# A change to a kernel

A Trainium2 kernel in Tile. Each change is traced through the code before it is run; then its result is given, and at the end why.

## The inputs

From the reference program:

~~~python
kernel_name = 'mk_flamingo_gated_d2_seqx_r4_0fbf85'
~~~

The reference program's inputs, by name, type and shape:

~~~text
x: float32 [4, 512, 256]
ctx_1024: float32 [4, 512, 256]
g_xattn: float32 [2]
g_ffn: float32 [2]
L0_xattn_Wq: float32 [256, 256]
L0_xattn_bq: float32 [256]
L0_xattn_Wk: float32 [256, 256]
L0_xattn_bk: float32 [256]
L0_xattn_Wv: float32 [256, 256]
L0_xattn_bv: float32 [256]
L0_xattn_Wo: float32 [256, 256]
L0_xattn_bo: float32 [256]
L0_ffn_W1: float32 [1024, 256]
L0_ffn_b1: float32 [1024]
L0_ffn_W2: float32 [256, 1024]
L0_ffn_b2: float32 [256]
L1_xattn_Wq: float32 [256, 256]
L1_xattn_Wk: float32 [256, 256]
L1_xattn_Wv: float32 [256, 256]
L1_ffn_W_router: float32 [256, 4]
L1_ffn_W1: float32 [4, 256, 1024]
L1_ffn_b1: float32 [4, 1024]
L1_ffn_Wo: float32 [1024, 256]
L1_ffn_bo: float32 [256]
L1_ffn_ln_gamma: float32 [256]
L1_ffn_ln_beta: float32 [256]
~~~

## The kernel

This version passes the check below. Lines that stand in the diff are not repeated here, as marked.

~~~python
from contextlib import ExitStack
import numpy as np
import concourse.bass as bass
import concourse.tile as tile
from concourse import mybir
from concourse.bass import ts
from concourse.masks import make_identity
from concourse._compat import with_exitstack
F32 = mybir.dt.float32
AF = mybir.ActivationFunctionType
# ... lines 11 to 396 stand in the diff
    i = {name: np.asarray(v) for name, v in inputs.items()}
# ... lines 398 to 417 stand in the diff
                i["L1_ffn_bo"], i["L1_ffn_ln_gamma"], i["L1_ffn_ln_beta"],
            ]
        ),
        "gates": np.concatenate([i["g_xattn"], i["g_ffn"]]),
        "w10": i["L0_ffn_W1"].T,
        "b10": i["L0_ffn_b1"].reshape(NF, P).T,
        "w20": i["L0_ffn_W2"].T,
        "wr": i["L1_ffn_W_router"],
        "w1e": i["L1_ffn_W1"],
        "b1e": i["L1_ffn_b1"],
        "wo1": i["L1_ffn_Wo"],
    }
    nc = _bacc.Bacc("TRN2", target_bir_lowering=False, num_devices=1)
    arrays, aps = {}, {}
    for name, v in a.items():
        arrays[f"in_{name}_dram"] = np.ascontiguousarray(v)
        aps[name] = nc.dram_tensor(f"in_{name}_dram", v.shape, F32, kind="ExternalInput").ap()
    out = nc.dram_tensor("out_dram", (B, S, D), F32, kind="ExternalOutput").ap()
    with tile.TileContext(nc) as tc:
        flamingo_kernel(tc, aps, out)
    r = _run(nc, [arrays], core_ids=[0])
    return r.results[0]["out_dram"]
~~~

## The check

Each version is built for the chip and then run in the instruction-level simulator with its race detector on. The run must end, and the outputs must be finite and agree with the reference within bounds. A version can fail by a data race, a semaphore race, a deadlock, NaN or inf, wrong values, a read of memory that it has not written, or a refusal by the build. The simulator fills memory that was never written with NaN and refuses most reads of bytes that still belong to an earlier tile. Tile gives a tile its slot at its first write; tiles of one tag take their slots in the order in which the code first writes them, while other ready work may be reordered; a deadlock over slots is found when the kernel is built.

## Change 1, to the kernel above

~~~diff
--- before.py
+++ after.py
@@ -11,386 +11,558 @@
 ALU = mybir.AluOpType
 AX = mybir.AxisListType
 PSUM = bass.MemoryType.PSUM
+ET = mybir.EngineType
 P = 128
 B, S, D = 4, 512, 256
 H, DK = 16, 16
 NT = S // P
 NC = D // P
-NG, HG = 4, 4
+HG = 4
 HP = 32
 VW = DK + 1
 FF, NF = 1024, 8
 NE = 4
 SCALE = 1.0 / np.sqrt(DK)
 DECAY = 0.1
-LAG = 3
+AHEAD = 5
+SPARE = (DK, 0)
 @with_exitstack
 def flamingo_kernel(ctx: ExitStack, tc: tile.TileContext, t: dict, out: bass.AP):
     nc = tc.nc
+    ctx.enter_context(
+        tc.manual_schedule(engines={ET.PE, ET.DVE, ET.Activation, ET.Pool})
+    )
     const = ctx.enter_context(tc.tile_pool(name="const", bufs=1))
     wts = ctx.enter_context(tc.tile_pool(name="wts", bufs=1))
-    act = ctx.enter_context(tc.tile_pool(name="act", bufs=2))
     sml = ctx.enter_context(tc.tile_pool(name="sml", bufs=4))
-    ps2 = ctx.enter_context(tc.tile_pool(name="ps2", bufs=3, space=PSUM))
-    ps1 = ctx.enter_context(tc.tile_pool(name="ps1", bufs=2, space=PSUM))
-    def pair_psum(name):
-        return ps2.tile([P, 2, 512], F32, tag="pair", name=name)
+    ps = ctx.enter_context(tc.tile_pool(name="ps", bufs=7, space=PSUM))
+    pso = ctx.enter_context(tc.tile_pool(name="pso", bufs=1, space=PSUM))
     def bank_psum(name):
-        return ps1.tile([P, 512], F32, tag="bank", name=name)
+        return ps.tile([P, 512], F32, tag="bank", name=name)
     x = [const.tile([P, NT, D], F32, tag=f"x{b}", name=f"x{b}") for b in range(B)]
     cT = [const.tile([P, NC, S], F32, tag=f"cT{b}", name=f"cT{b}") for b in range(B)]
     def load_batch(b):
         nc.sync.dma_start(out=x[b], in_=t["x"][b].rearrange("(n p) d -> p n d", p=P))
         nc.scalar.dma_start(out=cT[b], in_=t["ctxT"][b].rearrange("(c p) s -> p c s", p=P))
     def load_attn(layer):
-        wq = wts.tile([P, NC, NG * P], F32, tag="wq", name=f"wq{layer}")
-        wk = wts.tile([P, NC, NG * P], F32, tag="wk", name=f"wk{layer}")
-        wv = wts.tile([P, NC, D], F32, tag="wv", name=f"wv{layer}")
-        for w, src in ((wq, "wq"), (wk, "wk"), (wv, "wv")):
+        got = []
+        for src in ("wq", "wk", "wv"):
+            w = const.tile([P, NC, D], F32, tag=f"{src}{layer}", name=f"{src}{layer}")
             nc.sync.dma_start(out=w, in_=t[f"{src}{layer}"].rearrange("(c p) f -> p c f", p=P))
-        return wq, wk, wv
+            got.append(w)
+        return got
     load_batch(0)
-    attn_w = load_attn(0)
-    wo0 = const.tile([P, NC, D], F32, tag="wo0", name="wo0")
-    nc.scalar.dma_start(out=wo0, in_=t["wo0"].rearrange("(c p) f -> p c f", p=P))
-    qkb = const.tile([P, 3, NG], F32, tag="qkb", name="qkb")
-    nc.scalar.dma_start(out=qkb, in_=t["qkb"].rearrange("r p g -> p r g"))
+    attn_w = [load_attn(0)]
+    qkb = const.tile([P, 2, NC], F32, tag="qkb", name="qkb")
+    nc.scalar.dma_start(out=qkb, in_=t["qkb"].rearrange("r p t -> p r t"))
+    half = const.tile([P, 2], F32, tag="half", name="half")
+    nc.scalar.dma_start(out=half, in_=t["half"])
+    ext = const.tile([P, 2, 2, NT], F32, tag="ext", name="ext")
+    nc.scalar.dma_start(out=ext, in_=t["ext"])
     rows = const.tile([P, 6, D], F32, tag="rows", name="rows")
     nc.scalar.dma_start(out=rows, in_=t["rows"].partition_broadcast(P))
     bv0, bo0, b20, bo1, gam1, bet1 = (rows[:, i, :] for i in range(6))
     gates = const.tile([P, 4], F32, tag="gates", name="gates")
     nc.scalar.dma_start(out=gates, in_=t["gates"].partition_broadcast(P))
+    wo0 = const.tile([P, NC, D], F32, tag="wo0", name="wo0")
+    nc.scalar.dma_start(out=wo0, in_=t["wo0"].rearrange("(c p) f -> p c f", p=P))
     b10 = const.tile([P, NF], F32, tag="b10", name="b10")
     nc.scalar.dma_start(out=b10, in_=t["b10"])
     for b in range(1, B):
         load_batch(b)
-    w1q = wts.tile([P, NC, FF], F32, tag="w1", name="w1q")
+    wff = wts.tile([P, 4 * FF], F32, tag="wff", name="wff")
+    w1q = wff[:, 0 : 2 * FF].rearrange("p (c f) -> p c f", c=NC)
+    w2q = wff[:, 2 * FF : 4 * FF].rearrange("p (c f) -> p c f", c=NF)
     nc.sync.dma_start(out=w1q, in_=t["w10"].rearrange("(c p) f -> p c f", p=P))
-    w2q = wts.tile([P, NF, D], F32, tag="w2", name="w2q")
     nc.sync.dma_start(out=w2q, in_=t["w20"].rearrange("(c p) f -> p c f", p=P))
+    attn_w.append(load_attn(1))
     wr = const.tile([P, NC, NE], F32, tag="wr", name="wr")
     nc.scalar.dma_start(out=wr, in_=t["wr"].rearrange("(c p) e -> p c e", p=P))
     b1e = const.tile([NE, FF], F32, tag="b1e", name="b1e")
     nc.scalar.dma_start(out=b1e, in_=t["b1e"])
+    wo1 = const.tile([P, NF, D], F32, tag="wo1", name="wo1")
+    nc.sync.dma_start(out=wo1, in_=t["wo1"].rearrange("(c p) f -> p c f", p=P))
     ident = const.tile([P, P], F32, tag="ident", name="ident")
     make_identity(nc, ident)
     ones = const.tile([P, P], F32, tag="ones", name="ones")
     nc.gpsimd.memset(ones, 1.0)
-    eps = const.tile([P, 2], F32, tag="eps", name="eps")
-    nc.gpsimd.memset(eps[:, 0:1], 1e-5)
-    nc.gpsimd.memset(eps[:, 1:2], 1e-12)
+    power = const.tile([P, NT], F32, tag="power", name="power")
+    nc.gpsimd.memset(power, -0.5)
     pick = const.tile([NE, NE, P], F32, tag="pick", name="pick")
     for e in range(NE):
         nc.vector.tensor_copy(pick[:, e, :], ident[:NE, e : e + 1].to_broadcast([NE, P]))
     order = const.tile([P, NT, NE], F32, tag="order", name="order")
     for e in range(NE):
         nc.gpsimd.memset(order[:, :, e : e + 1], float(NE - e))
-    dec = const.tile([P, S + (NT - 1) * P], F32, tag="dec", name="dec")
+    tg = const.tile([P, 4], F32, tag="tg", name="tg")
+    nc.scalar.activation(tg, gates, AF.Tanh)
+    gx0, gx1, gf0, gf1 = (tg[:, i : i + 1] for i in range(4))
+    dec = const.tile([P, P], F32, tag="dec", name="dec")
     nc.gpsimd.iota(
-        dec, pattern=[[1, S + (NT - 1) * P]], base=-(NT - 1) * P, channel_multiplier=-1,
-        allow_small_or_imprecise_dtypes=True,
+        dec, pattern=[[1, P]], base=0, channel_multiplier=-1, allow_small_or_imprecise_dtypes=True
     )
     nc.scalar.activation(dec, dec, AF.Abs)
     nc.scalar.activation(dec, dec, AF.Exp, scale=-DECAY)
+    for row, g in ((bo0, gx0), (b20, gf0), (gam1, gf1), (bet1, gf1)):
+        nc.vector.tensor_scalar_mul(row, row, g)
+    att = tc.tile_pool(name="att", bufs=2)
+    act = att.__enter__()
+    kpos = act.tile([P, S], F32, tag="p", name="kpos", bufs=5)
+    nc.gpsimd.iota(
+        kpos, pattern=[[1, S]], base=0, channel_multiplier=0, allow_small_or_imprecise_dtypes=True
+    )
+    bqk = const.tile([P, 2, NC, 2], F32, tag="bqk", name="bqk")
+    for i in range(2):
+        for e in range(2):
+            nc.vector.tensor_scalar_mul(bqk[:, i, :, e], qkb[:, i, :], half[:, e : e + 1])
+    kext = []
+    for tt in range(NC):
+        kext.append([])
+        for e in range(2):
+            kx = act.tile([P, S], F32, tag=f"kx{tt}{e}", name=f"kx{tt}{e}", bufs=1)
+            beta = sml.tile([P, NT], F32, tag="beta", name=f"beta{tt}{e}")
+            nc.vector.tensor_scalar(beta, ext[:, e, 1, :], bqk[:, 1, tt, e : e + 1], None, ALU.add)
+            for kt in range(NT):
+                nc.vector.tensor_scalar(
+                    kx[:, ts(kt, P)], kpos[:, ts(kt, P)], ext[:, e, 0, kt : kt + 1],
+                    beta[:, kt : kt + 1], ALU.mult, ALU.add,
+                )
+            kext[tt].append(kx)
+    kone = const.tile([P, 2], F32, tag="kone", name="kone")
+    nc.gpsimd.memset(kone, 1.0)
+    nc.vector.tensor_tensor(kone, kone, half, ALU.subtract)
     VC = H * VW + HP - VW
     v_sb = []
     for i in range(2):
-        v = const.tile([P, NT, VC + 1], F32, tag=f"v{i}", name=f"v{i}")
+        v = act.tile([P, NT, VC + 1], F32, tag=f"v{i}", name=f"v{i}", bufs=1)
         nc.gpsimd.memset(v, 0.0)
         vh = v[:, :, 0 : H * VW].rearrange("p n (h w) -> p n h w", w=VW)
         for n in range(NT):
             nc.gpsimd.memset(vh[:, n, :, DK : DK + 1], 1.0)
         v_sb.append((v, vh))
+    tok = sml.tile([P, NT], F32, tag="tokpos", name="tokpos", bufs=1)
+    nc.gpsimd.iota(
+        tok, pattern=[[-P, NT]], base=0, channel_multiplier=-1, allow_small_or_imprecise_dtypes=True
+    )
     m_sb = []
-    for i in range(2):
-        m = const.tile([P, NT, HG, HP], F32, tag=f"m{i}", name=f"m{i}")
-        nc.gpsimd.memset(m, 0.0)
-        m_sb.append(m)
-    tg = const.tile([P, 4], F32, tag="tg", name="tg")
-    nc.scalar.activation(tg, gates, AF.Tanh)
-    gx0, gx1, gf0, gf1 = (tg[:, i : i + 1] for i in range(4))
-    for row, g in ((bo0, gx0), (b20, gf0), (gam1, gf1), (bet1, gf1)):
-        nc.vector.tensor_scalar_mul(row, row, g)
-    def quantize(w, name):
-        flat = w.rearrange("p a b -> p (a b)")
+    for layer in range(2):
+        m_sb.append([])
+        for e in range(2):
+            m = act.tile([P, NT, HG, HP], F32, tag=f"m{layer}{e}", name=f"m{layer}{e}", bufs=1)
+            nc.gpsimd.memset(m, 0.0)
+            if layer == 0:
+                for n in range(NT):
+                    r = SPARE[e] + 1 + n
+                    nc.gpsimd.memset(m[:, n, :, r : r + 1], -1.0)
+                    nc.vector.tensor_copy(
+                        m[:, n, :, r + NT : r + NT + 1],
+                        tok[:, n : n + 1].unsqueeze(1).to_broadcast([P, HG, 1]),
+                    )
+            m_sb[layer].append(m)
+    def quantize(flat, name):
+        thr = sml.tile([P, 2], F32, tag="qthr", name=f"qthr_{name}")
         part = sml.tile([P, 1], F32, tag="qpart", name=f"qpart_{name}")
-        nc.vector.tensor_reduce(part, flat, AX.X, ALU.add, apply_absolute_value=True)
-        tot = bank_psum(f"qtot_{name}")
-        nc.tensor.matmul(tot[:, 0:1], lhsT=ones, rhs=part, start=True, stop=True)
-        thr = sml.tile([P, 2], F32, tag="qthr", name=f"qthr_{name}")
-        mean = sml.tile([P, 1], F32, tag="qmean", name=f"qmean_{name}")
-        nc.vector.tensor_scalar(mean, tot[:, 0:1], 1.0 / (D * FF), 1e-5, ALU.mult, ALU.add)
-        nc.vector.tensor_scalar(thr[:, 0:1], mean, 0.5, None, ALU.mult)
-        nc.vector.tensor_scalar(thr[:, 1:2], mean, -0.5, None, ALU.mult)
-        for i in range(4):
-            piece = flat[:, ts(i, 512)]
-            neg = act.tile([P, 512], F32, tag="q2", name=f"neg_{name}{i}")
-            nc.vector.tensor_scalar(neg, piece, thr[:, 1:2], None, ALU.is_lt)
-            nc.vector.scalar_tensor_tensor(piece, piece, thr[:, 0:1], neg, ALU.is_gt, ALU.subtract)
-    def layernorm(src, dst, which, name):
+        def total():
+            nc.vector.tensor_reduce(part, flat, AX.X, ALU.add, apply_absolute_value=True)
+        def limits():
+            tot = bank_psum(f"qtot_{name}")
+            nc.tensor.matmul(tot[:, 0:1], lhsT=ones, rhs=part, start=True, stop=True)
+            mean = sml.tile([P, 1], F32, tag="qmean", name=f"qmean_{name}")
+            nc.vector.tensor_scalar(mean, tot[:, 0:1], 1.0 / (D * FF), 1e-5, ALU.mult, ALU.add)
+            nc.vector.tensor_scalar(thr[:, 0:1], mean, 0.5, None, ALU.mult)
+            nc.vector.tensor_scalar(thr[:, 1:2], mean, -0.5, None, ALU.mult)
+        def piece(i):
+            def run():
+                w = flat[:, ts(i, 512)]
+                neg = act.tile([P, 512], F32, tag="neg", name=f"neg_{name}{i}", bufs=1)
+                nc.vector.tensor_scalar(neg, w, thr[:, 1:2], None, ALU.is_lt)
+                nc.vector.scalar_tensor_tensor(w, w, thr[:, 0:1], neg, ALU.is_gt, ALU.subtract)
+            return run
+        return [total, limits, *(piece(i) for i in range(4))]
+    def layernorm(src, dst, eps, name):
         mv = sml.tile([P, NT, 2], F32, tag="mv", name=f"mv_{name}")
         for n in range(NT):
             st = sml.tile([P, 6], F32, tag="st", name=f"st_{name}{n}")
             nc.vector.bn_stats(st, src[:, n, :])
             nc.vector.bn_aggr(mv[:, n, :], st)
+        var = sml.tile([P, NT], F32, tag="var", name=f"var_{name}")
+        nc.gpsimd.tensor_scalar(var, mv[:, :, 1], eps, None, ALU.add)
         rstd = sml.tile([P, NT], F32, tag="rstd", name=f"rstd_{name}")
-        nc.scalar.activation(rstd, mv[:, :, 1], AF.Sqrt, bias=eps[:, which : which + 1])
-        nc.vector.reciprocal(rstd, rstd)
+        nc.gpsimd.tensor_tensor(rstd, var, power, ALU.pow)
+        fix = sml.tile([P, NT], F32, tag="fix", name=f"fix_{name}")
+        nc.gpsimd.tensor_tensor(fix, rstd, rstd, ALU.mult)
+        nc.gpsimd.tensor_tensor(fix, fix, var, ALU.mult)
+        nc.gpsimd.tensor_scalar(fix, fix, -0.5, 1.5, ALU.mult, ALU.add)
+        nc.gpsimd.tensor_tensor(rstd, rstd, fix, ALU.mult)
         for n in range(NT):
-            nc.vector.tensor_scalar(
+            nc.gpsimd.tensor_scalar(
                 dst[:, n, :], src[:, n, :], mv[:, n, 0:1], rstd[:, n : n + 1], ALU.subtract, ALU.mult
             )
-    def transposed(src, name):
-        dst = act.tile([P, NC, S], F32, tag="xT", name=f"xT_{name}")
-        for c in range(NC):
-            pt = bank_psum(f"pt_{name}{c}")
-            for n in range(NT):
-                nc.tensor.transpose(pt[:, ts(n, P)], src[:, n, ts(c, P)], ident)
-            nc.scalar.copy(dst[:, c, :], pt)
-        return dst
-    def normed(b, name):
-        xn = act.tile([P, NT, D], F32, tag="tok", name=f"xn_{name}", bufs=3)
-        layernorm(x[b], xn, 0, name)
-        return xn, transposed(xn, name)
-    def project_v(layer, b, wv):
-        v, vh = v_sb[b % 2]
-        for n2 in range(NT // 2):
-            pv = pair_psum(f"pv{layer}_{b}{n2}")
-            for i in range(2):
-                n = 2 * n2 + i
-                for c in range(NC):
-                    nc.tensor.matmul(
-                        pv[:, i, :D], lhsT=cT[b][:, c, ts(n, P)], rhs=wv[:, c, :],
-                        start=(c == 0), stop=(c == NC - 1),
-                    )
-                to = vh[:, n, :, 0:DK]
-                of = pv[:, i, :D].rearrange("p (h d) -> p h d", d=DK)
-                if layer == 0:
-                    nc.vector.tensor_tensor(to, of, bv0.rearrange("p (h d) -> p h d", d=DK), ALU.add)
-                else:
-                    nc.vector.tensor_scalar(to, of, 0.0, None, ALU.max)
-        return v
-    def attn_first(layer, b, g, xT, wq, wk):
-        nm = f"{layer}_{b}{g}"
-        pqk = pair_psum(f"pqk{nm}")
-        for i, (w, src) in enumerate(((wq, xT), (wk, cT[b]))):
-            for c in range(NC):
-                nc.tensor.matmul(
-                    pqk[:, i, :], lhsT=w[:, c, ts(g, P)], rhs=src[:, c, :],
-                    start=(c == 0), stop=(c == NC - 1),
-                )
-        q = act.tile([P, S], F32, tag="q", name=f"q{nm}")
-        k = act.tile([P, S], F32, tag="k", name=f"k{nm}")
-        if layer == 0:
-            nc.scalar.activation(q, pqk[:, 0, :], AF.Identity, bias=qkb[:, 0, g : g + 1])
-            nc.scalar.activation(k, pqk[:, 1, :], AF.Identity, bias=qkb[:, 1, g : g + 1])
-        else:
-            nc.scalar.activation(q, pqk[:, 0, :], AF.Relu)
-            nc.scalar.activation(k, pqk[:, 1, :], AF.Relu, bias=qkb[:, 2, g : g + 1])
-        m = m_sb[g % 2]
+    def transposed(src, dst, c, name):
+        pt = bank_psum(f"pt_{name}{c}")
         for n in range(NT):
-            for h2 in range(HG // 2):
-                psc = pair_psum(f"pm{nm}{n}{h2}")
-                for i in range(2):
-                    r = (2 * h2 + i) * HP
-                    nc.tensor.matmul(
-                        psc[:, i, :], lhsT=q[r : r + DK, ts(n, P)], rhs=k[r : r + DK, :],
-                        start=True, stop=True,
-                    )
-                nc.vector.tensor_reduce(m[:, n, 2 * h2 : 2 * h2 + 2, DK], psc, AX.X, ALU.max)
-        pm = bank_psum(f"pmT{nm}")
-        for n in range(NT):
-            nc.tensor.transpose(pm[:, ts(n, P)], m[:, n].rearrange("p h w -> p (h w)"), ident)
-        q2 = act.tile([P, S], F32, tag="q2", name=f"q2{nm}")
-        nc.vector.tensor_tensor(q2, q, pm, ALU.subtract)
-        return q2, k
-    def attn_second(layer, b, g, q2, k, v, o):
-        nm = f"{layer}_{b}{g}"
-        po = bank_psum(f"po{nm}")
-        def weighted(kt, h2, p):
-            for i in range(2):
-                j = 2 * h2 + i
-                c0 = (g * HG + j) * VW
-                nc.tensor.matmul(
-                    po[j * HP : (j + 1) * HP, :], lhsT=v[:, kt, c0 : c0 + HP], rhs=p[:, i, :],
-                    start=(kt == 0), stop=(kt == NT - 1),
-                )
-        behind = []
-        for kt in range(NT):
-            for h2 in range(HG // 2):
-                psc = pair_psum(f"psc{nm}{kt}{h2}")
-                for i in range(2):
-                    r = (2 * h2 + i) * HP
-                    nc.tensor.matmul(
-                        psc[:, i, :], lhsT=k[r : r + VW, ts(kt, P)], rhs=q2[r : r + VW, :],
-                        start=True, stop=True,
-                    )
-                p = act.tile([P, 2, S], F32, tag="p", name=f"p{nm}{kt}{h2}", bufs=5)
-                nc.scalar.activation(p, psc, AF.Exp, scale=SCALE)
-                if layer == 0:
-                    d0 = (NT - 1 - kt) * P
-                    d = dec[:, d0 : d0 + S].unsqueeze(1).to_broadcast([P, 2, S])
-                    eng = nc.gpsimd if h2 == 0 else nc.vector
-                    eng.tensor_tensor(p, p, d, ALU.mult)
-                behind.append((kt, h2, p))
-                if len(behind) > LAG:
-                    weighted(*behind.pop(0))
-        for unit in behind:
-            weighted(*unit)
-        oT = act.tile([P, S], F32, tag="oT", name=f"oT{nm}")
-        nc.scalar.copy(oT, po)
-        pn = bank_psum(f"pn{nm}")
-        for n in range(NT):
-            nc.tensor.transpose(pn[:, ts(n, P)], oT[:, ts(n, P)], ident)
-        pn = pn.rearrange("p (n h w) -> p n h w", h=HG, w=HP)
-        rec = sml.tile([P, NT, HG], F32, tag="rec", name=f"rec{nm}")
-        nc.vector.reciprocal(rec, pn[:, :, :, DK])
-        if layer == 1:
-            nc.vector.tensor_scalar_mul(rec, rec, gx1)
-        ov = o[:, :, g * HG * DK : (g + 1) * HG * DK].rearrange("p n (h d) -> p n h d", d=DK)
-        for n in range(NT):
-            nc.vector.tensor_tensor(
-                ov[:, n], pn[:, n, :, 0:DK], rec[:, n].unsqueeze(2).to_broadcast([P, HG, DK]), ALU.mult
-            )
-    def attn_out(layer, b, o):
-        if layer == 1:
-            nc.gpsimd.tensor_tensor(x[b], x[b], o, ALU.add)
-            return
-        oT = transposed(o, f"o{b}")
-        nc.gpsimd.tensor_tensor(x[b], x[b], bo0.unsqueeze(1).to_broadcast([P, NT, D]), ALU.add)
-        residual(b, oT, NC, wo0, gx0, f"wo{b}")
-    def residual(b, aT, chunks, w, g, name):
-        for n2 in range(NT // 2):
-            py = pair_psum(f"py_{name}{n2}")
-            for i in range(2):
+            nc.tensor.transpose(pt[:, ts(n, P)], src[:, n, ts(c, P)], ident)
+        nc.scalar.copy(dst[:, c, :], pt)
+    def residual(b, n2, aT, chunks, w, g, name):
+        py = []
+        def half_of(i):
+            def run():
+                if i == 0:
+                    py.append(bank_psum(f"py_{name}{n2}").rearrange("p (i d) -> p i d", i=2))
                 n = 2 * n2 + i
                 for c in range(chunks):
                     nc.tensor.matmul(
-                        py[:, i, :D], lhsT=aT[:, c, ts(n, P)], rhs=w[:, c, :],
+                        py[0][:, i, :], lhsT=aT[:, c, ts(n, P)], rhs=w[:, c, :],
                         start=(c == 0), stop=(c == chunks - 1),
                     )
-            xs = x[b][:, 2 * n2 : 2 * n2 + 2, :]
-            nc.vector.scalar_tensor_tensor(xs, py[:, :, :D], g, xs, ALU.mult, ALU.add)
-    def attention(layer, weights, meanwhile=()):
-        wq, wk, wv = weights
-        pending, per_b = None, {}
-        for b in range(B):
-            for other in meanwhile[b : b + 1]:
-                other()
-            xT = normed(b, f"a{layer}_{b}")[1]
-            v = project_v(layer, b, wv)
-            o = act.tile([P, NT, D], F32, tag="tok", name=f"o{layer}_{b}", bufs=3)
-            per_b[b] = (v, o)
-            for g in range(NG):
-                got = attn_first(layer, b, g, xT, wq, wk)
-                if pending is not None:
-                    finish(layer, pending, per_b)
-                pending = (b, g, *got)
-        finish(layer, pending, per_b)
-    def finish(layer, pending, per_b):
-        b, g, q2, k = pending
-        v, o = per_b[b]
-        attn_second(layer, b, g, q2, k, v, o)
-        if g == NG - 1:
-            attn_out(layer, b, o)
+                if i == 1:
+                    xs = x[b][:, 2 * n2 : 2 * n2 + 2, :]
+                    nc.vector.scalar_tensor_tensor(xs, py[0], g, xs, ALU.mult, ALU.add)
+            return run
+        return [half_of(0), half_of(1)]
+    groups = [(layer, b, g // 2, g % 2) for layer in range(2) for b in range(B) for g in range(4)]
+    xTs, qs, ks, q2s, pos, os_ = {}, {}, {}, {}, {}, {}
+    ps_exp = {}
+    def prepare(layer, b):
+        nm = f"a{layer}_{b}"
+        st = {}
+        def norm():
+            st["xn"] = act.tile([P, NT, D], F32, tag="xn", name=f"xn_{nm}", bufs=2)
+            layernorm(x[b], st["xn"], 1e-5, nm)
+        def turn(c):
+            def run():
+                if c == 0:
+                    xTs[layer, b] = act.tile([P, NC, S], F32, tag="xT", name=f"xT_{nm}", bufs=3)
+                transposed(st["xn"], xTs[layer, b], c, nm)
+            return run
+        def values(n2):
+            def run():
+                wv = attn_w[layer][2]
+                vh = v_sb[b % 2][1]
+                pv = bank_psum(f"pv{nm}{n2}").rearrange("p (i d) -> p i d", i=2)
+                for i in range(2):
+                    n = 2 * n2 + i
+                    for c in range(NC):
+                        nc.tensor.matmul(
+                            pv[:, i, :], lhsT=cT[b][:, c, ts(n, P)], rhs=wv[:, c, :],
+                            start=(c == 0), stop=(c == NC - 1),
+                        )
+                for i in range(2):
+                    to = vh[:, 2 * n2 + i, :, 0:DK]
+                    of = pv[:, i, :].rearrange("p (h d) -> p h d", d=DK)
+                    if layer == 0:
+                        nc.vector.tensor_tensor(to, of, bv0.rearrange("p (h d) -> p h d", d=DK), ALU.add)
+                    else:
+                        nc.scalar.activation(to, of, AF.Relu)
+            return run
+        return [norm, turn(0), turn(1), values(0), values(1)]
+    def project(layer, b, tt):
+        nm = f"{layer}_{b}{tt}"
+        wq, wk, _ = attn_w[layer]
+        def product(w, src, name):
+            pp = bank_psum(f"{name}{nm}")
+            for c in range(NC):
+                nc.tensor.matmul(
+                    pp, lhsT=w[:, c, ts(tt, P)], rhs=src[:, c, :], start=(c == 0), stop=(c == NC - 1)
+                )
+            return pp
+        def queries():
+            pq = product(wq, xTs[layer, b], "pq")
+            for e in range(2):
+                q = act.tile([P, S], F32, tag="q", name=f"q{nm}{e}", bufs=4)
+                if layer == 0:
+                    nc.scalar.activation(
+                        q, pq, AF.Identity, bias=bqk[:, 0, tt, e : e + 1], scale=half[:, e : e + 1]
+                    )
+                else:
+                    nc.scalar.activation(q, pq, AF.Relu, scale=half[:, e : e + 1])
+                qs[layer, b, tt, e] = q
+        def keys():
+            pk = product(wk, cT[b], "pk")
+            for e in range(2):
+                k = act.tile([P, S], F32, tag="k", name=f"k{nm}{e}", bufs=5)
+                if layer == 0:
+                    nc.vector.scalar_tensor_tensor(
+                        k, pk, half[:, e : e + 1], kext[tt][e], ALU.mult, ALU.add
+                    )
+                else:
+                    nc.scalar.activation(
+                        k, pk, AF.Relu, bias=kone[:, e : e + 1], scale=half[:, e : e + 1]
+                    )
+                ks[layer, b, tt, e] = k
+        return [queries, keys]
+    def score(out_, lhs, rhs, i, n):
+        r = slice(i * HP, (i + 1) * HP)
+        nc.tensor.matmul(out_, lhsT=lhs[r, ts(n, P)], rhs=rhs[r, :], start=True, stop=True)
+    def maxima(v, i):
+        g = groups[v // NT]
+        n = v % NT
+        pm = bank_psum(f"pm{v}{i}")
+        score(pm, qs[g], ks[g], i, n)
+        m = m_sb[g[0]][g[3]]
+        nc.vector.tensor_reduce(m[:, n, i, SPARE[g[3]] : SPARE[g[3]] + 1], pm, AX.X, ALU.max)
+    def shift(s):
+        g = groups[s]
+        m = m_sb[g[0]][g[3]]
+        pm = bank_psum(f"pmT{s}")
+        for n in range(NT):
+            nc.tensor.transpose(pm[:, ts(n, P)], m[:, n].rearrange("p h w -> p (h w)"), ident)
+        q2 = act.tile([P, S], F32, tag="q2", name=f"q2_{s}", bufs=2)
+        nc.vector.tensor_tensor(q2, qs[g], pm, ALU.subtract)
+        q2s[g] = q2
+    def weights(u, pair):
+        g = groups[u // NT]
+        kt = u % NT
+        p = act.tile([P, 2, S], F32, tag="p", name=f"p{u}{pair}", bufs=5)
+        banks = []
+        for i in range(2):
+            psc = bank_psum(f"psc{u}{pair}{i}")
+            score(psc, ks[g], q2s[g], 2 * pair + i, kt)
+            banks.append(psc)
+        for i in range(2):
+            nc.scalar.activation(p[:, i, :], banks[i], AF.Exp, scale=SCALE)
+        if g[0] == 0:
+            d = p[:, :, ts(kt, P)]
+            nc.gpsimd.tensor_tensor(d, d, dec.unsqueeze(1).to_broadcast([P, 2, P]), ALU.mult)
+        ps_exp[u, pair] = p
+    def weighted(u):
+        layer, b, tt, e = groups[u // NT]
+        kt = u % NT
+        if kt == 0:
+            pos[u // NT] = pso.tile([P, S], F32, tag="po", name=f"po{u // NT}")
+        po = pos[u // NT]
+        for i in range(HG):
+            c0 = (8 * tt + 2 * i + e) * VW
+            nc.tensor.matmul(
+                po[i * HP : (i + 1) * HP, :], lhsT=v_sb[b % 2][0][:, kt, c0 : c0 + HP],
+                rhs=ps_exp[u, i // 2][:, i % 2, :], start=(kt == 0), stop=(kt == NT - 1),
+            )
+    def finish(s):
+        layer, b, tt, e = groups[s]
+        st = {}
+        def keep():
+            st["oT"] = act.tile([P, S], F32, tag="oT", name=f"oT{s}", bufs=2)
+            nc.scalar.copy(st["oT"], pos[s])
+        def divide():
+            pn = bank_psum(f"pn{s}")
+            for n in range(NT):
+                nc.tensor.transpose(pn[:, ts(n, P)], st["oT"][:, ts(n, P)], ident)
+            pn = pn.rearrange("p (n h w) -> p n h w", h=HG, w=HP)
+            rec = sml.tile([P, NT, HG], F32, tag="rec", name=f"rec{s}")
+            nc.vector.reciprocal(rec, pn[:, :, :, DK])
+            if layer == 1:
+                nc.vector.tensor_scalar_mul(rec, rec, gx1)
+            if (tt, e) == (0, 0):
+                os_[layer, b] = act.tile([P, NT, D], F32, tag="o", name=f"o{layer}_{b}", bufs=2)
+            ov = os_[layer, b].rearrange("p n (t i e d) -> p n t i e d", t=NC, i=HG, e=2)
+            nc.vector.tensor_tensor(
+                ov[:, :, tt, :, e, :], pn[:, :, :, 0:DK],
+                rec.unsqueeze(3).to_broadcast([P, NT, HG, DK]), ALU.mult,
+            )
+            if layer == 1 and (tt, e) == (1, 1):
+                nc.gpsimd.tensor_tensor(x[b], x[b], os_[layer, b], ALU.add)
+        return keep, divide
     def ffn0(b):
-        xT = normed(b, f"f0_{b}")[1]
-        nc.gpsimd.tensor_tensor(x[b], x[b], b20.unsqueeze(1).to_broadcast([P, NT, D]), ALU.add)
-        h = act.tile([P, NF, S], F32, tag="big", name=f"h{b}")
-        for f2 in range(NF // 2):
-            ph = pair_psum(f"ph{b}{f2}")
-            for i in range(2):
-                f = 2 * f2 + i
+        st = {}
+        def turn_o(c):
+            def run():
+                if c == 0:
+                    st["oT"] = act.tile([P, NC, S], F32, tag="xT", name=f"oTT{b}", bufs=3)
+                    nc.gpsimd.tensor_tensor(
+                        x[b], x[b], bo0.unsqueeze(1).to_broadcast([P, NT, D]), ALU.add
+                    )
+                transposed(os_[0, b], st["oT"], c, f"o{b}")
+            return run
+        def late(k, n2, *args):
+            def run():
+                if (args[-1], n2) not in st:
+                    st[args[-1], n2] = residual(b, n2, st[args[0]], *args[1:])
+                st[args[-1], n2][k]()
+            return run
+        def norm():
+            st["xn"] = act.tile([P, NT, D], F32, tag="xn", name=f"xn_f0_{b}", bufs=2)
+            layernorm(x[b], st["xn"], 1e-5, f"f0_{b}")
+            nc.gpsimd.tensor_tensor(
+                x[b], x[b], b20.unsqueeze(1).to_broadcast([P, NT, D]), ALU.add
+            )
+        def turn(c):
+            def run():
+                if c == 0:
+                    st["xT"] = act.tile([P, NC, S], F32, tag="xT", name=f"xTf0_{b}", bufs=3)
+                transposed(st["xn"], st["xT"], c, f"f0_{b}")
+            return run
+        def hidden(f):
+            def run():
+                if f == 0:
+                    st["h"] = act.tile([P, NF, S], F32, tag="h", name=f"h{b}", bufs=1)
+                ph = bank_psum(f"ph{b}{f}")
                 for c in range(NC):
                     nc.tensor.matmul(
-                        ph[:, i, :], lhsT=w1q[:, c, ts(f, P)], rhs=xT[:, c, :],
+                        ph, lhsT=w1q[:, c, ts(f, P)], rhs=st["xT"][:, c, :],
                         start=(c == 0), stop=(c == NC - 1),
                     )
-                nc.scalar.activation(h[:, f, :], ph[:, i, :], AF.Relu, bias=b10[:, f : f + 1])
-        residual(b, h, NF, w2q, gf0, f"f0{b}")
-    def ffn1(b, w1e, wo1):
-        xn, xT = normed(b, f"f1_{b}")
-        plg = bank_psum(f"plg{b}")[:, 0 : NT * NE].rearrange("p (n e) -> p n e", e=NE)
-        for n in range(NT):
-            for c in range(NC):
-                nc.tensor.matmul(
-                    plg[:, n, :], lhsT=xT[:, c, ts(n, P)], rhs=wr[:, c, :],
-                    start=(c == 0), stop=(c == NC - 1),
-                )
-        top = sml.tile([P, NT], F32, tag="top", name=f"top{b}")
-        nc.vector.tensor_reduce(top, plg, AX.X, ALU.max)
-        oh = sml.tile([P, NT, NE], F32, tag="oh", name=f"oh{b}")
-        nc.vector.tensor_tensor(oh, plg, top.unsqueeze(2).to_broadcast([P, NT, NE]), ALU.is_ge)
-        nc.vector.tensor_tensor(oh, oh, order, ALU.mult)
-        nc.vector.tensor_reduce(top, oh, AX.X, ALU.max)
-        nc.vector.tensor_tensor(oh, oh, top.unsqueeze(2).to_broadcast([P, NT, NE]), ALU.is_equal)
-        poh = bank_psum(f"poh{b}")
-        for n in range(NT):
-            nc.tensor.transpose(poh[:NE, ts(n, P)], oh[:, n, :], ident)
-        ohT = sml.tile([NE, S], F32, tag="ohT", name=f"ohT{b}", bufs=2)
-        nc.scalar.copy(ohT, poh[:NE, :])
-        xm = act.tile([P, NE, NC, S], F32, tag="big", name=f"xm{b}")
-        for e in range(NE):
-            pe = bank_psum(f"pe{b}{e}")
-            nc.tensor.matmul(pe, lhsT=pick[:, e, :], rhs=ohT, start=True, stop=True)
-            for c in range(NC):
-                nc.vector.tensor_tensor(xm[:, e, c, :], xT[:, c, :], pe, ALU.mult)
-        a = act.tile([P, NF, S], F32, tag="big", name=f"a{b}")
-        for f2 in range(NF // 2):
-            ph = pair_psum(f"pg{b}{f2}")
-            for i in range(2):
-                f = 2 * f2 + i
-                for e in range(NE):
-                    for c in range(NC):
-                        nc.tensor.matmul(
-                            ph[:, i, :], lhsT=w1e[:, e, c, ts(f, P)], rhs=xm[:, e, c, :],
-                            start=(e == 0 and c == 0), stop=False,
-                        )
-                nc.tensor.matmul(ph[:, i, :], lhsT=b1e[:, ts(f, P)], rhs=ohT, start=False, stop=True)
-            nc.scalar.activation(a[:, 2 * f2 : 2 * f2 + 2, :], ph, AF.Gelu)
-        nc.gpsimd.tensor_tensor(xn, xn, bo1.unsqueeze(1).to_broadcast([P, NT, D]), ALU.add)
-        y = act.tile([P, NT, D], F32, tag="tok", name=f"y{b}", bufs=3)
+                nc.scalar.activation(st["h"][:, f, :], ph, AF.Relu, bias=b10[:, f : f + 1])
+            return run
+        nothing = lambda: None
+        return [
+            turn_o(0), turn_o(1),
+            *(late(k, n2, "oT", NC, wo0, gx0, f"wo{b}") for n2 in range(2) for k in range(2)),
+            norm, nothing, nothing, nothing,
+            turn(0), turn(1),
+            *(hidden(f) for f in range(NF)),
+            *(late(k, n2, "h", NF, w2q, gf0, f"f0{b}") for n2 in range(2) for k in range(2)),
+        ]
+    n_units = len(groups) * NT
+    places: dict[tuple[int, int], list] = {}
+    def place(jobs, first, last):
+        for k, job in enumerate(jobs):
+            at = int(2 * (first + (k + 0.5) * (last - first) / len(jobs)))
+            places.setdefault((at // 2, at % 2), []).append(job)
+    for s in range(len(groups)):
+        places.setdefault((NT * s - 1, 0), []).append(lambda s=s: shift(s))
+        keep, divide = finish(s)
+        places.setdefault((NT * s + NT, 0), []).append(keep)
+        places.setdefault((NT * s + NT + 1, 0), []).append(divide)
+    for layer in range(2):
+        for b in range(B):
+            first = 4 * NT * (B * layer + b)
+            if first:
+                norm, *rest = prepare(layer, b)
+                place([norm], first - 15, first - 14)
+                place(rest, first - 12, first - 9)
+                place(project(layer, b, 0), first - 8, first - 6)
+            place(project(layer, b, 1), first, first + 2)
+    place(quantize(wff[:, 0 : 2 * FF], "w1"), 4, 10)
+    place(quantize(wff[:, 2 * FF : 4 * FF], "w2"), 10, 16)
+    for b, (first, last) in enumerate(((18, 42), (42, 62), (62, 80), (80, 96))):
+        place(ffn0(b), first, last)
+    for job in prepare(0, 0) + project(0, 0, 0):
+        job()
+    for u in range(-AHEAD, n_units + 2):
+        v = u + AHEAD
+        for pair in range(2):
+            if v < n_units:
+                maxima(v, 2 * pair)
+                maxima(v, 2 * pair + 1)
+            if 0 <= u < n_units:
+                weights(u, 1 - pair)
+            if pair == 0 and 1 <= u <= n_units:
+                weighted(u - 1)
+            for job in places.pop((u, pair), ()):
+                job()
+    assert not places, sorted(places)
+    att.__exit__(None, None, None)
+    act = ctx.enter_context(tc.tile_pool(name="moe", bufs=2))
+    w1e = act.tile([P, NE, NC, FF], F32, tag="w1e", name="w1e", bufs=1)
+    for e in range(NE):
+        nc.sync.dma_start(out=w1e[:, e], in_=t["w1e"][e].rearrange("(c p) f -> p c f", p=P))
+    def route(b):
+        st = {}
+        def norm():
+            st["xn"] = act.tile([P, NT, D], F32, tag="xn", name=f"xn_f1_{b}")
+            layernorm(x[b], st["xn"], 1e-5, f"f1_{b}")
+            nc.gpsimd.tensor_tensor(
+                x[b], x[b], bet1.unsqueeze(1).to_broadcast([P, NT, D]), ALU.add
+            )
+        def turn(c):
+            def run():
+                if c == 0:
+                    st["xT"] = act.tile([P, NC, S], F32, tag="xT", name=f"xTf1_{b}")
+                transposed(st["xn"], st["xT"], c, f"f1_{b}")
+            return run
+        def logits():
+            plg = bank_psum(f"plg{b}")[:, 0 : NT * NE].rearrange("p (n e) -> p n e", e=NE)
+            for n in range(NT):
+                for c in range(NC):
+                    nc.tensor.matmul(
+                        plg[:, n, :], lhsT=st["xT"][:, c, ts(n, P)], rhs=wr[:, c, :],
+                        start=(c == 0), stop=(c == NC - 1),
+                    )
+            top = sml.tile([P, NT], F32, tag="top", name=f"top{b}")
+            nc.vector.tensor_reduce(top, plg, AX.X, ALU.max)
+            oh = sml.tile([P, NT, NE], F32, tag="oh", name=f"oh{b}")
+            nc.vector.tensor_tensor(oh, plg, top.unsqueeze(2).to_broadcast([P, NT, NE]), ALU.is_ge)
+            nc.vector.tensor_tensor(oh, oh, order, ALU.mult)
+            nc.vector.tensor_reduce(top, oh, AX.X, ALU.max)
+            nc.vector.tensor_tensor(oh, oh, top.unsqueeze(2).to_broadcast([P, NT, NE]), ALU.is_equal)
+            st["oh"] = oh
+        def turn_oh():
+            poh = bank_psum(f"poh{b}")
+            for n in range(NT):
+                nc.tensor.transpose(poh[:NE, ts(n, P)], st["oh"][:, n, :], ident)
+            st["ohT"] = sml.tile([NE, S], F32, tag="ohT", name=f"ohT{b}", bufs=2)
+            nc.scalar.copy(st["ohT"], poh[:NE, :])
+        def masked(e):
+            def run():
+                if e == 0:
+                    st["xm"] = act.tile([P, NE, NC, S], F32, tag="xm", name=f"xm{b}")
+                pe = bank_psum(f"pe{b}{e}")
+                nc.tensor.matmul(pe, lhsT=pick[:, e, :], rhs=st["ohT"], start=True, stop=True)
+                for c in range(NC):
+                    nc.vector.tensor_tensor(st["xm"][:, e, c, :], st["xT"][:, c, :], pe, ALU.mult)
+                if e == 0:
+                    nc.gpsimd.tensor_tensor(
+                        st["xn"], st["xn"], bo1.unsqueeze(1).to_broadcast([P, NT, D]), ALU.add
+                    )
+            return run
+        return st, [norm, turn(0), turn(1), logits, turn_oh, *(masked(e) for e in range(NE))]
+    def experts(b, st, meanwhile):
+        meanwhile = list(meanwhile)
+        def other():
+            if meanwhile:
+                meanwhile.pop(0)()
+        a = act.tile([P, NF, S], F32, tag="a", name=f"a{b}", bufs=1)
+        other()
+        for f in range(NF):
+            ph = bank_psum(f"pg{b}{f}")
+            for e in range(NE):
+                for c in range(NC):
+                    nc.tensor.matmul(
+                        ph, lhsT=w1e[:, e, c, ts(f, P)], rhs=st["xm"][:, e, c, :],
+                        start=(e == 0 and c == 0), stop=False,
+                    )
+            nc.tensor.matmul(ph, lhsT=b1e[:, ts(f, P)], rhs=st["ohT"], start=False, stop=True)
+            nc.scalar.activation(a[:, f, :], ph, AF.Gelu)
+            other()
+        y = act.tile([P, NT, D], F32, tag="y", name=f"y{b}")
         for n2 in range(NT // 2):
-            py = pair_psum(f"pyf1_{b}{n2}")
+            py = bank_psum(f"pyf1_{b}{n2}").rearrange("p (i d) -> p i d", i=2)
             for i in range(2):
                 n = 2 * n2 + i
                 for f in range(NF):
                     nc.tensor.matmul(
-                        py[:, i, :D], lhsT=a[:, f, ts(n, P)], rhs=wo1[:, f, :],
+                        py[:, i, :], lhsT=a[:, f, ts(n, P)], rhs=wo1[:, f, :],
                         start=(f == 0), stop=(f == NF - 1),
                     )
             sl = slice(2 * n2, 2 * n2 + 2)
-            nc.vector.tensor_tensor(y[:, sl, :], py[:, :, :D], xn[:, sl, :], ALU.add)
-        layernorm(y, y, 1, f"y{b}")
-        nc.gpsimd.tensor_tensor(x[b], x[b], bet1.unsqueeze(1).to_broadcast([P, NT, D]), ALU.add)
-        nc.gpsimd.tensor_tensor(y, y, gam1.unsqueeze(1).to_broadcast([P, NT, D]), ALU.mult)
-        nc.vector.tensor_tensor(y, y, x[b], ALU.add)
-        nc.sync.dma_start(out=out[b].rearrange("(n p) d -> p n d", p=P), in_=y)
-    attention(
-        0, attn_w,
-        (lambda: None, lambda: quantize(w1q, "w1"), lambda: quantize(w2q, "w2")),
-    )
-    attn_w = load_attn(1)
+            nc.vector.tensor_tensor(y[:, sl, :], py, st["xn"][:, sl, :], ALU.add)
+            other()
+        layernorm(y, y, 1e-12, f"y{b}")
+        for n in range(NT):
+            nc.vector.tensor_tensor(y[:, n, :], y[:, n, :], gam1, ALU.mult)
+            nc.vector.tensor_tensor(y[:, n, :], y[:, n, :], x[b][:, n, :], ALU.add)
+            nc.sync.dma_start(out=out[b, ts(n, P), :], in_=y[:, n, :])
+    st, jobs = route(0)
+    for job in jobs:
+        job()
     for b in range(B):
-        ffn0(b)
-    w1e = wts.tile([P, NE, NC, FF], F32, tag="w1", name="w1e")
-    for e in range(NE):
-        nc.sync.dma_start(out=w1e[:, e], in_=t["w1e"][e].rearrange("(c p) f -> p c f", p=P))
-    wo1 = wts.tile([P, NF, D], F32, tag="w2", name="wo1")
-    nc.sync.dma_start(out=wo1, in_=t["wo1"].rearrange("(c p) f -> p c f", p=P))
-    attention(1, attn_w)
-    for b in range(B):
-        ffn1(b, w1e, wo1)
-def _padded_cols(w):
-    o = np.zeros((D, H, HP), w.dtype)
-    o[:, :, :DK] = w.reshape(D, H, DK)
-    return o.reshape(D, H * HP)
-def _padded_bias(b, spare):
-    o = np.zeros((NG, HG, HP), np.float32)
-    o[:, :, DK] = spare
-    if b is not None:
-        o[:, :, :DK] = b.reshape(NG, HG, DK)
-    return o.reshape(NG, P).T
+        following = route(b + 1) if b + 1 < B else (None, [])
+        experts(b, st, following[1])
+        st = following[0]
+def _extra_rows():
+    o = np.zeros((HG, HP, 2, 2, NT), np.float32)
+    for e in range(2):
+        o[:, SPARE[e], e, 1, :] = 1.0
+        for n in range(NT):
+            for kt in range(NT):
+                o[:, SPARE[e] + 1 + n, e, 0, kt] = DECAY / SCALE * np.sign(n - kt)
+                o[:, SPARE[e] + 1 + NT + n, e, 1, kt] = -DECAY / SCALE * np.sign(n - kt)
+    return o.reshape(P, 2, 2, NT)
+def _halves():
+    o = np.zeros((HG, 2, DK, 2), np.float32)
+    for e in range(2):
+        o[:, e, :, e] = 1.0
+    return o.reshape(P, 2)
 def kernel(**inputs):
     import concourse.bacc as _bacc
     from concourse.bass_utils import run_bass_kernel_spmd as _run
@@ -398,20 +570,18 @@
     a = {
         "x": i["x"],
         "ctxT": i["ctx_1024"].transpose(0, 2, 1),
-        "wq0": _padded_cols(i["L0_xattn_Wq"].T),
-        "wk0": _padded_cols(i["L0_xattn_Wk"].T),
+        "wq0": i["L0_xattn_Wq"].T,
+        "wk0": i["L0_xattn_Wk"].T,
         "wv0": i["L0_xattn_Wv"].T,
         "wo0": i["L0_xattn_Wo"].T,
-        "wq1": _padded_cols(i["L1_xattn_Wq"].T),
-        "wk1": _padded_cols(i["L1_xattn_Wk"].T),
+        "wq1": i["L1_xattn_Wq"].T,
+        "wk1": i["L1_xattn_Wk"].T,
         "wv1": i["L1_xattn_Wv"].T,
         "qkb": np.stack(
-            [
-                _padded_bias(i["L0_xattn_bq"], 0.0),
-                _padded_bias(i["L0_xattn_bk"], 1.0),
-                _padded_bias(None, 1.0),
-            ]
+            [i["L0_xattn_bq"].reshape(NC, P).T, i["L0_xattn_bk"].reshape(NC, P).T]
         ),
+        "half": _halves(),
+        "ext": _extra_rows(),
         "rows": np.stack(
             [
                 i["L0_xattn_bv"], i["L0_xattn_bo"], i["L0_ffn_b2"],
~~~

### Trace

1. The hunks, in order.
 - Head: `AHEAD = 5`, `SPARE = (DK, 0)`, and program order on PE, DVE, Activation and Pool through `tc.manual_schedule`.
 - Pools: PSUM becomes `ps` (7 banks, tag "bank") and `pso` (1, tag "po"). A pool "att" is later replaced by "moe". Both layers' weights sit in `const`, and `wff` holds w1 and w2.
 - Attention: q and k are unpadded, with `half` masks. `ext`, `kext`, `kone` and four `m` tiles are new, and `dec` is 128 wide.
 - `layernorm`: Pool with `ALU.pow`.
 - `places` interleaves jobs with 128 units; the expert part is pipelined.
 - Host: `_extra_rows`, `_halves`, raw Wq and Wk.

2. Does PSUM fit? 7 + 1 = 8 tiles of 512 fp32, 2 KiB each, which is exactly the eight banks.

3. SBUF bytes per partition, with 32-byte padding.
 - const: x 16384, cT 16384, six weights 12288, rows 6144, wo0 2048, b1e 4096, wo1 8192, ident and ones 1024, pick 2048, dec 512, small tiles 416 = 69536.
 - wts: 16384.
 - sml: ten tags of 128, rec and oh 512, ohT 4096, tokpos 32 = 5920.
 - att: p 20480, kx 8192, v 9216 (4·288·4·2), m 8192, neg 2048, xn 8192, xT 12288, q 8192, k 10240, q2 4096, oT 4096, o 8192, h 16384 = 119808.
 - The total is 211648 against 208 KiB = 212992, leaving 1344 bytes. The Trainium skill's SBUF page gives 208 KiB as approximate, so a small reserve elsewhere is the residual risk. "moe" needs 106496, less than att.

4. Does program order meet a slot whose release lies later in the code? Group s has maxima at u = 4s-5..4s-2, `shift` at (4s-1,0), weights at 4s..4s+3, `keep` at (4s+4,0) and `divide` at (4s+5,0).
 - q (4): groups 4 and 5 are written at (8,1). They replace 0 and 1, last read at (-1,0) and (3,0). Groups 6 and 7 at (16,1) replace 2 and 3, read until (11,0).
 - k (5): group 5 at (9,1) replaces 0, read until (3,1). Group 9 at (25,1) replaces 4, read until (19,1).
 - p (5): `weights(u, 1)` precedes `weighted(u - 1)`, so three are live. `kpos` shares the tag but is read only before the loop.
 - po (1): group s+1 starts in `weighted(4s+4)` at u = 4s+5, after `keep(s)`. At u = 4s+4, `weighted(4s+3)` comes before the jobs.
 - The final group is kept at 128 and divided at 129; the range ends at 129, so `assert not places` holds.

5. Longer lifetimes.
 - Batch index bi has first = 16·bi; its xT lives from first-12 to (first,1). ffn0 jobs fall at 18-42, 42-62, 62-80 and 80-96. After the xT made before the loop, the sequence of xT intervals is 4-16.5, 18.5-23.5, 20-32.5, 28.5-37.5, 36-48.5, 42-46.5, 50.5-58, 52-64.5, 62-66, 68-80.5, 69.5-76.5, 80-83.5, 84-96.5, 87-93, 100 on. Each starts after the one three before it ends.
 - xn (2): 47-52, 49-53, 65-69, 67-71, 81-85, 84-88; two apart never overlap.
 - o (2): batch 2 is first written at 37, after batch 0's `turn_o(1)` at 19. Layer 1 batch 0 at 69 follows batch 2's at 63, and batch 1 at 85 follows batch 3's at 81.
 - h (1): each h ends before the next `hidden(0)`.

6. Bank tags: `py` is opened in one job and closed in the next, a whole unit later in ffn0(0), with at least eight "bank" tiles between. A strict ring of seven would wait on an access later in PE order. Tile instead allocates slots from a free pool, so six remain to turn over while py is held. No other bank tile outlives its own job. This does not cycle.

7. Data order. `values` for bi writes `v_sb[b % 2]` at first-11 and first-10; the last reader of bi-2 is at first-16. Layer 1 norms at 49, 65, 81 and 97 follow ffn0 ends at 41, 61, 79 and 95. Quantizing w1 and w2 ends by 16, before `hidden(0)` at 30. o of batch 0 is complete at (17,0), before 18.

8. Are the 32-row scores right? In tile tt, rows 32i..32i+31 hold heads 2i and 2i+1; `half` zeroes the other head. Layer 0 q has zero spare rows, so maxima are unaffected by k's extras. After `shift`, q2 holds -max, then 1 for query tile n in row 1+n, and position in row 5+n, because `tok` is -128n-p and is subtracted. k supplies 0.4·sign(n-kt)·kpos and -0.4·sign(n-kt). Times SCALE 0.25 this gives 0.1·sign·(kpos-qpos), which is -0.1 times the distance for n>kt and for n<kt. At n = kt it is zero, and `p[:, :, ts(kt, P)]` is multiplied by `dec`. All of exp, decay and the ones column match the old product.

9. Layer 1: k spare rows are Relu(0+1) = 1, but q2 is nonzero only at SPARE there. The masked head's other rows have q2 = 0. Rows 16 and 0 match e = 0 and 1. v column 17·(8tt+2i+e) matches output order (t i e d). The largest slice ends at 287 of 288.

10. PSUM accumulation: po's four groups lie in different quadrants, which the Trainium skill's PSUM page calls independent. In py, pv and plg each group finishes before the next start clears bits, and data stays. Row-tile scores write separate bank tiles.

11. Operands: each DVE op has one PSUM tensor at most; Pool touches only SBUF. `ov[:, :, tt, :, e, :]` has three free dims. Activation accepts a pointer scale and bias. For `ALU.pow` on Pool, the Trainium skill does not say; the Newton step `1.5 - 0.5·r²·var` preserves a correct root.

12. Expert part: eleven `other()` calls cover nine route jobs. xn, xT, xm and ohT have two slots, and batch b+2 starts after batch b is done. `a` is reused after its last matmul. x gets `bet1` after its norm, and xn gets `bo1` before y. w1e takes att's bytes, whose releases Tile tracks.

13. Weighing: no certain fault is found. The riskiest new access is the py bank held across many bank tiles, closed by free-pool allocation and short lives elsewhere. The 1344-byte margin and Pool `pow` are lesser doubts. A pass is forecast.

Verdict before the run: it passes the check (chance of passing: 82 in 100).

### Result

The version passed the check. It also gave the right result on a Trainium2 chip.

## Why change 1 passed

A near version deadlocked:

~~~text
DeadlockException: Deadlock detected!
Tile xn_a1_0_2674 (needed by I-2697, InstTensorScalarPtr from kernel.py::198) is waiting for a slot of tag 'xn' of pool 'att' (bufs=1); all of that tag's slots are held by xn_f0_1_2543.
If the tiles on a line above must be live at the same time, raise bufs= for their tag or give some of them another tag.
  line 606, in kernel: with tile.TileContext(nc) as tc:
~~~

From that version to this one:

~~~diff
--- before.py
+++ after.py
@@ -108,5 +108,5 @@
     att = tc.tile_pool(name="att", bufs=2)
     act = att.__enter__()
-    kpos = act.tile([P, S], F32, tag="p", name="kpos", bufs=6)
+    kpos = act.tile([P, S], F32, tag="p", name="kpos", bufs=5)
     nc.gpsimd.iota(
         kpos, pattern=[[1, S]], base=0, channel_multiplier=0, allow_small_or_imprecise_dtypes=True
@@ -228,5 +228,5 @@
         st = {}
         def norm():
-            st["xn"] = act.tile([P, NT, D], F32, tag="xn", name=f"xn_{nm}", bufs=1)
+            st["xn"] = act.tile([P, NT, D], F32, tag="xn", name=f"xn_{nm}", bufs=2)
             layernorm(x[b], st["xn"], 1e-5, nm)
         def turn(c):
@@ -314,5 +314,5 @@
         g = groups[u // NT]
         kt = u % NT
-        p = act.tile([P, 2, S], F32, tag="p", name=f"p{u}{pair}", bufs=6)
+        p = act.tile([P, 2, S], F32, tag="p", name=f"p{u}{pair}", bufs=5)
         banks = []
         for i in range(2):
@@ -381,5 +381,5 @@
             return run
         def norm():
-            st["xn"] = act.tile([P, NT, D], F32, tag="xn", name=f"xn_f0_{b}", bufs=1)
+            st["xn"] = act.tile([P, NT, D], F32, tag="xn", name=f"xn_f0_{b}", bufs=2)
             layernorm(x[b], st["xn"], 1e-5, f"f0_{b}")
             nc.gpsimd.tensor_tensor(
~~~

The likeliest place to break was the "xn" tag, shared by two interleaved jobs. By the `place` arithmetic, `ffn0(1)` runs its norm at (47,0) and its last transpose of that tile, `turn(1)`, at (51,1). The norm of `prepare(1, 0)` falls at (49,1), in between, so two tiles must be live. `name=f"xn_{nm}", bufs=2` and `name=f"xn_f0_{b}", bufs=2` provide two slots.

The near version had `bufs=1` in both lines. Its message names exactly this pair: `xn_a1_0_2674` waits for the slot held by `xn_f0_1_2543`, needed by I-2697, an InstTensorScalarPtr, which matches the `nc.gpsimd.tensor_scalar` into `dst` in `layernorm`.

The rest of the cycle is likely, since the message does not print it. `tc.manual_schedule` keeps Pool and PE in code order. With Pool stopped at (49,1), the layer-0 decay multiply of unit 50 cannot run. `weighted(50)` needs it and stands on PE before the `turn(1)` that would free the slot.

Rule, from the message and the code: under fixed engine order, tiles of one tag whose lives overlap need as many slots when the older tile's last read depends on work that stands behind the newer tile's first write. Earlier norms do not collide: `ffn0(0)` holds its tile over 24 to 29, against 17 to 21 and 33 to 37 for the neighbouring attention batches.

The trace in hindsight. The forecast was right. Step 5 decided it: its list "47-52, 49-53" is the very pair in the message, and it shows that two slots suffice there. Step 13 ranked the `py` bank as riskiest, while the near run broke on "xn".

Recounted and agreeing: the total of 211648 bytes, the q, k and po orders, the xT intervals, and eleven `other()` calls for nine jobs.

The result settles the doubts about the SBUF margin in step 3, the held `py` slot in step 6, which leaned on free-pool allocation, and the acceptance of `ALU.pow` on Pool in step 11. The chip result came from its own run, reported as right.

To carry over. When a change fixes engine order and interleaves jobs by hand, compute for each shared tag the first write and last read of every tile in the schedule, and check that `bufs` covers the largest overlap.
